# A change to a kernel

A Trainium2 kernel in raw Bass. Each change is traced through the code before it is run; then its result is given, and at the end why.

## The inputs

From the reference program:

~~~python
kernel_name = 'mk_gnn_ffn_d1_gnn_r8_32ab7c'
~~~

The reference program's inputs, by name, type and shape:

~~~text
x: float32 [12500, 256]
src: int32 [212500]
dst: int32 [212500]
L0_gnn_W_layer: float32 [256, 256]
L0_gnn_b_layer: float32 [256]
L0_gnn_w_a1: float32 [1, 256]
L0_gnn_b_a1: float32 [1]
L0_gnn_w_a2: float32 [1, 256]
L0_gnn_b_a2: float32 [1]
L0_ffn_W_gat: float32 [256, 16]
L0_ffn_att_src: float32 [4, 4]
L0_ffn_att_dst: float32 [4, 4]
L0_ffn_b_gat: float32 [16]
L0_ffn_ln_gamma: float32 [16]
L0_ffn_ln_beta: float32 [16]
L0_ffn_W1: float32 [4, 256, 512]
L0_ffn_b1: float32 [4, 512]
L0_ffn_W2: float32 [4, 512, 256]
L0_ffn_b2: float32 [4, 256]
L0_ffn_edge_index: int32 [2, 131072]
~~~

## The kernel

This version passes the check below. Parts that the changes do not touch are left out, as marked.

~~~python
from contextlib import ExitStack, contextmanager
import numpy as np
import concourse.bass as bass
from concourse import mybir
FP32 = mybir.dt.float32
I32 = mybir.dt.int32
BF16 = mybir.dt.bfloat16
ALU = mybir.AluOpType
ACT = mybir.ActivationFunctionType
AX = mybir.AxisListType
P = 128
NODES = 12500
D = 256
TILES = -(-NODES // P)
PADDED = TILES * P
LAST = NODES - (TILES - 1) * P
# ... lines 17 to 20 left out
HE = HEADS * EXPERTS
# ... lines 22 to 27 left out
GW_IN = 24
ROW = D + 1
U = 16
class Graph:
    def __init__(self, edges, step_unit):
# ... lines 33 to 35 left out
        self.steps = U * -(-(self.tiles + TILES - 1) // U)
        self.jj = -(-(self.cols + TILES) // P)
        self.q = self.jj * P
GNN = Graph(212500, U)
CHUNKS = -(-GNN.steps // P)
LAST_STEPS = GNN.steps - (CHUNKS - 1) * P
CHUNK_ASKS, CHUNK_DONE = 10, 62
EXP_FIRST, EXP_EVERY, EXP_MEANWHILE = 36, 7, 11
GATE = Graph(131072, U)
class Tally:
# ... lines 46 to 48 left out
    def add(self, ins, k=1):
        ins.then_inc(self.sem, k)
# ... lines 51 to 59 left out
def loop(eng, count, *tallies):
    starts, made = [t.n for t, _ in tallies], [t.made for t, _ in tallies]
    with eng.Fori(0, count) as i:
# ... lines 63 to 84 left out
def program(nc, a, out, consts):
    ctx = ExitStack()
    with ctx:
# ... lines 88 to 94 left out
        stash = dram("stash", (GNN.steps // 8, P, 8, D))
        x1_rows = dram("x1_rows", (PADDED, D))
        xT_tiles = dram("xT_tiles", (TILES, P, 2 * P))
        gate_table = dram("gate_table", (PADDED, GW_IN))
        y_rows = dram("y_rows", (PADDED, EXPERTS * D))
        gate_blocks = dram("gate_blocks", (P, GATE.jj), I32)
        gate_blocks_f = dram("gate_blocks_f", (1, GATE.q))
        last_steps = dram("last_steps", (TILES, 1), I32)
        R1 = sb("R1", [P, GATE.q * GW_IN])
        WK = sb("WK", [P, 17552])
        FK = sb("FK", [P, GATE.q])
        FI = sb("FI", [P, GATE.q])
        S, E, A = WK[:, 0:4112], WK[:, 4112:11792], WK[:, 11792:17552]
        sort_bufs = [S[:, 0:W], S[:, W:2 * W]]
        spare = E[:, 0:1024]
        XR = R1[:, 0:TILES * D].rearrange("p (t d) -> p t d", d=D)
        ACC = R1[:, 0:TILES * 257].rearrange("p (t d) -> p t d", d=257)
        G = R1[:, :].rearrange("p (q w) -> p q w", w=GW_IN)
        KS = A[:, 0:GNN.q]
        GI, SC = A[:, GNN.q:2 * GNN.q], A[:, 2 * GNN.q:3 * GNN.q]
        ident, iota_row = sb("ident", [P, P]), sb("iota_row", [P, P])
        signs, part_id = sb("signs", [P, 8]), sb("part_id", [P, 1])
        stat = sb("stat", [P, TILES, 2])
        rstd, shift = sb("rstd", [P, TILES]), sb("shift", [P, TILES])
        eps = sb("eps", [P, 1])
        att, att_prod = sb("att", [P, 2, HE]), sb("att_prod", [P, 2, HE])
        gate_w = sb("gate_w", [P, 2, GW_IN])
        idx_slots = sb("idx_slots", [P, U], I32)
        waited = sb("waited", [P, 1 + 2 * GNN.steps // U])
        ones_row = sb("ones_row", [1, P])
        state = sb("state", [1, 4])
        joined, factor = sb("joined", [1, 2]), sb("factor", [P, 4])
        joined_block = sb("joined_block", [1, 1], I32)
        step_blocks = sb("step_blocks", [1, P], I32)
        col, row, carry = sb("col", [P, 2]), sb("row", [1, 2 * P]), sb("carry", [1, P + 1])
        ccol = sb("ccol", [P, 1])
        ps = ctx.enter_context(nc.psum_tensor("ps", [P, 8 * 512], FP32))
        nb = A[:, GNN.q:]
        xn = [nb[:, s * 256:(s + 1) * 256] for s in range(2)]
        xT = [nb[:, 512 + s * 256:768 + s * 256] for s in range(2)]
        lin = [nb[:, 1024 + s * 258:1024 + (s + 1) * 258] for s in range(2)]
# ... lines 136 to 139 left out
        proj = nb[:, 2400:2916].rearrange("p (k n) -> p k n", k=2)
        bias_row = nb[0:1, 2916:3174]
        bn = E[:, 1024:1024 + 6 * TILES].rearrange("p (t s) -> p t s", s=6)
        psT = [ps[:, 2048 + s * 512:2048 + s * 512 + 256] for s in range(2)]
        psL = [ps[:, 3072 + s * 512:3072 + s * 512 + 258] for s in range(2)]
# ... lines 145 to 150 left out
        xn_ready, xn_turned, xT_ready = sem("xn_ready"), sem("xn_turned"), sem("xT_ready")
        lin_ready, lin_copied = sem("lin_ready"), sem("lin_copied")
        rows_out = [sem(f"rows_out{s}") for s in range(2)]
# ... lines 154 to 157 left out
        landed = [sem(f"landed{s}") for s in range(U)]
        rows_kept = sem("rows_kept")
        blocks_ready = sem("blocks_ready")
# ... lines 161 to 172 left out
        y_ready, y_copied = sem("y_ready"), sem("y_copied")
        y_out = [sem(f"y_out{s}") for s in range(2)]
        exp_ready, exp_done = sem("exp_ready"), sem("exp_done")
        agg_ready, agg_done = sem("agg_ready"), sem("agg_done")
        messages_ready, high_ready, rest_ready = sem("messages_ready"), sem("high_ready"), sem("rest_ready")
        middle_ready, low_ready = sem("middle_ready"), sem("low_ready")
        gate_in, gates_need = sem("gate_in"), sem("gates_need")
        fin_in = [sem(f"fin_in{s}") for s in range(4)]
        fin_ready = sem("fin_ready")
        fin_out = [sem(f"fin_out{s}") for s in range(4)]
        block = ctx.enter_context(nc.Block())
        NP2 = TILES // 2
        GATE_KEPT = 2 * GATE.steps // U
        GNN_HOTS = GNN.steps
        f_scan = [WK[:, i * GATE.q:(i + 1) * GATE.q] for i in range(13)]
        R1_FREE = TILES * 257
        first_rows = R1[:, R1_FREE:R1_FREE + U * ROW].rearrange("p (s w) -> p s w", w=ROW)
        gbuf = [v.rearrange("p (s w) -> p s w", w=257) for v in
                (S[:, 0:U * 257], E[:, 2048:2048 + U * 257])]
        hot = E[:, 0:U * P].rearrange("p (s n) -> p s n", n=P)
        c_scan = [R1[:, R1_FREE + U * ROW + i * P:R1_FREE + U * ROW + (i + 1) * P] for i in range(8)]
        c_scan += [E[:, 6160 + i * P:6160 + (i + 1) * P] for i in range(8)]
        c_keys, c_scores, c_rows, c_weights = c_scan[12:16]
        gate_slots = WK[:, 16400:16400 + U * GW_IN].rearrange("p (s w) -> p s w", w=GW_IN)
        xin = [E[:, 4096 + s * 1792:4096 + (s + 1) * 1792].rearrange("p (t d) -> p t d", d=D)
               for s in range(2)]
        SEVEN = 7
        SEVENS = TILES // SEVEN
        norm7 = [S[:, s * 2048:s * 2048 + SEVEN * D] for s in range(2)]
        xT7 = [A[:, s * 2048:s * 2048 + SEVEN * D] for s in range(2)]
        table7 = [E[:, s * 512:s * 512 + SEVEN * GW_IN] for s in range(2)]
        ps7 = [ps[:, 2048 + s * 512:2048 + s * 512 + SEVEN * GW_IN] for s in range(2)]
        w1 = WK[:, 0:4096].rearrange("p (k f) -> p k f", k=2)
        w2 = WK[:, 4096:8192].rearrange("p (c d) -> p c d", d=D)
        hidT = WK[:, 8192:10240].rearrange("p (s f n) -> p s f n", s=2, f=4)
        xe = WK[:, 10240:11264].rearrange("p (s t k n) -> p s t k n", s=2, t=2, k=2)
# ... lines 209 to 215 stand in the diff
        rest = WK[:, 17120:17440].rearrange("p (h s w) -> p h s w", h=2, w=20)
        def tiles_of(first, n):
            return WK[:, first:first + TILES * n].rearrange("p (t n) -> p t n", n=n)
        sums, agg, squares = tiles_of(6400, 20), tiles_of(8400, HE), tiles_of(10000, HE)
        den, scores, gates, beaten = (tiles_of(11600 + 400 * i, 4) for i in range(4))
        mu, var = WK[:, 13200:13200 + TILES], WK[:, 13300:13300 + TILES]
        gat_bias, gamma, beta = (WK[:, 13400 + HE * i:13400 + HE * (i + 1)] for i in range(3))
        yin = R1[:, 0:4096].rearrange("p (s n) -> p s n", s=4)
        x1in, mixed = (R1[:, 4096 + 1024 * i:5120 + 1024 * i].rearrange("p (s n) -> p s n", s=4) for i in range(2))
        GROUPS = TILES // 2
        @block.sync
        def _(sp):
            for dst_, src_ in ((ident, consts["ident"]), (iota_row, consts["iota_row"]),
                               (signs, consts["signs"]), (part_id, consts["part_id"])):
                sp.dma_start(dst_[:, :], src_).then_inc(consts_in, 16)
            sp.wait_ge(filled, 4)
            def load_keys(rows, cols, parts):
                n = rows.shape[0] // parts
                r, c = (sort_bufs[i].bitcast(I32) for i in range(2))
                sp.dma_start(r[0:parts, 0:n], rows.rearrange("(p c) -> p c", p=parts)).then_inc(keys_in, 16)
# ... lines 236 to 238 left out
            x_tiles = a["x"][0:(TILES - 1) * P, :].rearrange("(t p) d -> p t d", p=P)
            for c in range(7):
                n = 14 if c < 6 else 13
                sp.dma_start(XR[:, 14 * c:14 * c + n, :], x_tiles[:, 14 * c:14 * c + n, :]).then_inc(x_in[c], 16)
            sp.dma_start(XR[0:LAST, TILES - 1, :], a["x"][(TILES - 1) * P:, :]).then_inc(x_in[6], 16)
# ... lines 244 to 249 left out
            sp.dma_start(bias_row[0:1, 0:D], a["b_layer"].rearrange("(o n) -> o n", o=1)).then_inc(w_in, 16)
            for i, name in enumerate(("b_a2", "b_a1")):
                sp.dma_start(ba[:, i:i + 1], a[name].rearrange("(o n) -> o n", o=1)).then_inc(w_in, 16)
            def rows(table, width, base, pair):
                for s in range(2):
                    sp.wait_ge(lin_copied, base + pair * 2 + s + 1)
                    sp.dma_start(table[bass.ds((pair * 2 + s) * P, P), :], lin[s][:, 0:width]).then_inc(rows_out[s], 16)
                    if table is h_table:
                        sp.dma_start(table[bass.ds((pair * 2 + s) * P + PADDED, P), :],
                                     lin[s][:, 1:1 + width]).then_inc(rows_out[s], 16)
            with sp.Fori(0, NP2) as i:
# ... lines 261 to 264 left out
            for w, name in enumerate(("att_src", "att_dst")):
                sp.dma_start(att[:, w, :], a[name].rearrange("h e -> (h e)").partition_broadcast(P)).then_inc(gate_w_in, 16)
# ... lines 267 to 273 left out
            with sp.Fori(1, GNN.steps // 32) as i:
# ... lines 275 to 277 left out
            sp.wait_ge(summed, GNN.steps)
            for s in range(2):
                sp.dma_start(xin[s], x_tiles[:, 7 * s:7 * s + 7, :]).then_inc(xg_in[s], 16)
            with sp.Fori(0, 5) as i:
# ... lines 282 to 288 left out
            sp.dma_start(xin[1][0:LAST, 6, :], a["x"][(TILES - 1) * P:, :]).then_inc(xg_last, 16)
# ... lines 290 to 294 left out
            with sp.Fori(0, SEVENS // 2) as i:
# ... lines 296 to 313 left out
            sp.dma_start(b2_all.rearrange("p e d -> p (e d)"),
                         a["b2"].rearrange("e d -> (e d)").partition_broadcast(P)).then_inc(weights_in, 16)
            def load_xe(g, s):
                sp.dma_start(xe[:, s].rearrange("p t k n -> p t (k n)"),
                             xT_tiles[bass.ds(g * 2, 2), :, :].rearrange("t p n -> p t n")).then_inc(xe_in[s], 16)
            def store_y(g, s):
                sp.dma_start(y_rows[bass.ds(g * 2 * P, 2 * P), :].rearrange("(t p) n -> p t n", p=P),
                             ystage[:, s].rearrange("p t e d -> p t (e d)")).then_inc(y_out[s], 16)
            load_xe(0, 0)
            load_xe(1, 1)
            def next_group(g, s, load):
                sp.wait_ge(y_copied, (g + 1) * EXPERTS)
                store_y(g, s)
                if load:
                    load_xe(g + 2, s)
            with sp.Fori(0, GROUPS // 2 - 1) as i:
                for s in range(2):
                    next_group(i * 2 + s, s, True)
            next_group(GROUPS - 3, 0, True)
            next_group(GROUPS - 2, 1, False)
            next_group(GROUPS - 1, 0, False)
            sp.wait_ge(blocks_ready, 1)
            sp.dma_start(gate_blocks, f_scan[11][:, 0:GATE.jj].bitcast(I32)).then_inc(gate_in, 16)
            sp.wait_ge(gate_in, 16)
            sp.dma_start(f_scan[12][0:1, :].bitcast(I32), gate_blocks.rearrange("p (o j) -> o (p j)", o=1)).then_inc(gate_in, 16)
# ... lines 339 to 354 stand in the diff
            def load_mix(t, s):
                sp.dma_start(yin[:, s, :], y_rows[bass.ds(t * P, P), :]).then_inc(fin_in[s], 16)
                sp.dma_start(x1in[:, s, :], x1_rows[bass.ds(t * P, P), :]).then_inc(fin_in[s], 16)
            for s in range(4):
                load_mix(s, s)
            with sp.Fori(0, 23) as i:
                for s in range(4):
                    sp.wait_ge(fin_out[s], 16 * (i + 1))
                    load_mix(4 * i + 4 + s, s)
            for s in range(2):
                sp.wait_ge(fin_out[s], 16 * 24)
                load_mix(96 + s, s)
        @block.gpsimd
        def _(pool):
            r, c = (sort_bufs[i].bitcast(I32) for i in range(2))
            pool.memset(waited[:, :], 0.0)
            pool.memset(r, PAD_ROW).then_inc(filled, 1)
            pool.memset(c, 0).then_inc(filled, 1)
            pool.memset(XR[:, TILES - 1, :], 0.0).then_inc(filled, 2)
            staged = Tally(idx_staged, 2 + 2 * GNN.steps // U)
            def hold(n):
                pool.tensor_tensor(waited[:, bass.ds(n, 1)] if not isinstance(n, int) else waited[:, n:n + 1], waited[:, 0:1], waited[:, 0:1], ALU.add)
            kept = Tally(rows_kept)
# ... lines 378 to 382 left out
            def gather_resident(g, table, idx, slot, dest):
                turns = g.steps // U
                base = slots_used[0]
                def keep(i, h):
# ... lines 387 to 389 left out
                def stage(i, h):
                    pool.wait_ge(idx_staged, staged.add(pool.tensor_copy(
                        idx_slots[:, 8 * h:8 * h + 8], idx[:, bass.ds(i * U + 8 * h, 8)])))
# ... lines 393 to 397 left out
                with loop(pool, turns - 1, (staged, 2), (kept, 2)) as i:
                    for h in range(2):
                        pool.wait_ge(rows_kept, keep(i, h))
                        stage(i + 1, h)
                for h in range(2):
                    keep(turns - 1, h)
                slots_used[0] += turns
            for s in range(2):
                pool.wait_ge(rows_out[s], 32 * NP2)
            def first_half(i, h, first):
                pool.wait_ge(idx_staged, 2 * i + h + 1)
                if not first:
# ... lines 410 to 416 left out
            with pool.Fori(1, GNN.steps // U) as i:
                for h in range(2):
                    first_half(i, h, False)
            slots_used[0] += GNN.steps // U
# ... lines 421 to 423 left out
            pool.wait_ge(norm_ready, TILES)
            pool.memset(R1[:, GATE.steps * GW_IN:], 0.0)
            gather_resident(GATE, gate_table, FI.bitcast(I32),
                            lambda h: gate_slots[:, 8 * h:8 * h + 8, :],
                            lambda i, h: G[:, bass.ds(i * U + 8 * h, 8), :])
            def rest_of(i, h):
                pool.wait_ge(high_ready, 2 * i + h + 1)
                pool.tensor_tensor(rest[:, h], G[:, bass.ds(i * U + 8 * h, 8), 0:20], parts[:, h, :, 0, :],
# ... lines 432 to 434 left out
                pool.tensor_tensor(parts[:, h, :, 2, :], rest[:, h], parts[:, h, :, 1, :],
                                   ALU.subtract).then_inc(low_ready, 1)
            rest_of(0, 0)
            with pool.Fori(0, GATE.steps // U) as i:
                low(i, 0)
                rest_of(i, 1)
                low(i, 1)
                rest_of(i + 1, 0)
        @block.scalar
        def _(act):
            act.wait_ge(stat_ready, 1)
            act.activation(rstd[:, :], stat[:, :, 1], ACT.Sqrt, bias=eps[:, :]).then_inc(std_ready, 1)
            for k in range(4):
                act.wait_ge(prep_turned, 4)
                act.copy(proj[:, k % 2, (k // 2) * P:(k // 2 + 1) * P], ps[:, 2048 + k * P:2048 + (k + 1) * P]).then_inc(prep_copied, 1)
            act.wait_ge(prep_turned, 5)
            for kd in range(2):
                act.copy(proj[:, kd, D:D + 2], ps[:, 2560 + 2 * kd:2562 + 2 * kd]).then_inc(prep_copied, 1)
            act.copy(bias_row[0:1, D:D + 2], ps[0:1, 3072:3074]).then_inc(prep_copied, 1)
            act.wait_ge(std_ready, 2)
# ... lines 455 to 481 stand in the diff
            def gathered(i):
                for h in range(2):
                    for s in range(8 * h, 8 * h + 8):
                        act.wait_ge(landed[s], (i + 1) * 16)
                    act.dma_start(stash[bass.ds(2 * i + h, 1)].rearrange("o p s d -> p (o s) d"),
                                  first_rows[:, 8 * h:8 * h + 8, 0:D]).then_inc(stashed[h], 16)
                    act.copy(SC[:, bass.ds(i * U + 8 * h, 8)],
                             first_rows[:, 8 * h:8 * h + 8, D]).then_inc(a_kept, 1)
                    stage(i + 1, h)
            def chunk_exps(c):
                act.wait_ge(exp_ready, c + 1)
                act.activation(c_scan[11], c_scan[11], ACT.Exp)
                act.activation(joined[0:1, 0:1], joined[0:1, 0:1], ACT.Exp).then_inc(exp_done, 1)
            for h in range(2):
                stage(0, h)
            with act.Fori(0, EXP_FIRST) as i:
                gathered(i)
            with act.Fori(0, EXP_MEANWHILE) as c:
                chunk_exps(c)
                with act.Fori(0, EXP_EVERY) as i:
                    gathered(c * EXP_EVERY + EXP_FIRST + i)
            with act.Fori(EXP_FIRST + EXP_MEANWHILE * EXP_EVERY, GNN.steps // U) as i:
                gathered(i)
            with act.Fori(EXP_MEANWHILE, CHUNKS) as c:
# ... lines 506 to 509 left out
            def normalise_seven(g, s, first):
                if not first:
                    act.wait_ge(norm_turned, 4 * g - 4)
                for z in range(SEVEN):
                    normalise(norm7[s][:, z * D:(z + 1) * D], ACC, g * SEVEN + z).then_inc(norm_ready, 1)
            def keep_table(g, s, i):
                act.wait_ge(table_summed, g + 1)
                if i is not None:
                    act.wait_ge(table_out[s], i * 16)
                act.copy(table7[s], ps7[s]).then_inc(table_ready, 1)
# ... lines 520 to 525 left out
            with act.Fori(1, SEVENS // 2 - 1) as i:
# ... lines 527 to 533 left out
            def gelu(n, e, first):
                if not first:
# ... lines 536 to 542 left out
            with act.Fori(1, GROUPS) as g:
                for e in range(EXPERTS):
                    gelu(g * EXPERTS + e, e, False)
            for hd in range(HEADS):
                act.wait_ge(exp_ready, CHUNKS + 1 + hd)
                act.activation(f_scan[10], f_scan[9], ACT.Exp).then_inc(exp_done, 1)
            act.wait_ge(messages_ready, 1)
            def high(i, h, first=False):
                if not first:
                    act.wait_ge(agg_ready, 2 * i + h - 1)
                act.copy(parts[:, h, :, 0, :], G[:, bass.ds(i * U + 8 * h, 8), 0:20]).then_inc(high_ready, 1)
            def middle(i, h):
                act.wait_ge(rest_ready, 2 * i + h + 1)
                act.copy(parts[:, h, :, 1, :], rest[:, h]).then_inc(middle_ready, 1)
# ... lines 557 to 561 left out
            with act.Fori(1, GATE.steps // U) as i:
# ... lines 563 to 570 left out
            def store(t, s, rows=P):
                act.wait_ge(fin_ready, t + 1)
                o = out[bass.ds(t * P, P), :] if rows == P else out[(TILES - 1) * P:, :]
                act.dma_start(o, mixed[0:rows, s, :]).then_inc(fin_out[s], 16)
            with act.Fori(0, 24) as i:
# ... lines 576 to 582 left out
        def _(dve):
            done, ask = Tally(dve_done), Tally(to_turn)
            def link(ins, tally=None):
                tally = tally or done
                dve.wait_ge(tally.sem, tally.add(ins))
# ... lines 588 to 591 left out
            dve.memset(ones_row[:, :], 1.0).then_inc(dve_done, 1)
            done.local = 2
            dve.wait_ge(consts_in, 64)
            for c in range(7):
                dve.wait_ge(x_in[c], 16 if c < 6 else 32)
                with loop(dve, 2, (done, 7)) as i:
                    for s in range(7):
                        t = 14 * c + 7 * i + s
                        done.add(dve.bn_stats(bn[:, bass.ds(t, 1), :].rearrange("p o s -> p (o s)"),
                                              XR[:, bass.ds(t, 1), :].rearrange("p o d -> p (o d)")))
# ... lines 602 to 616 left out
            dve.engine_nop().then_inc(stat_ready, 1)
# ... lines 618 to 620 left out
            dve.tensor_add(bias_row[0:1, D:D + 2], bias_row[0:1, D:D + 2], ba).then_inc(proj_ready, 1)
            def sort(g):
                cur = [0]
                n = g.edges // (HEADER_PARTS if g is GNN else P)
                parts = HEADER_PARTS if g is GNN else P
                r, c = (sort_bufs[i].bitcast(I32) for i in range(2))
# ... lines 627 to 677 left out
            def spread(g, keys):
# ... lines 679 to 682 left out
                bufs = [E[:, i * g.q:(i + 1) * g.q].bitcast(I32) for i in range(4)]
                cu, at = keys.bitcast(I32), -1
                for bit in range(6, -1, -1):
# ... lines 686 to 692 left out
                    o = new if bit else keys.bitcast(I32)
# ... lines 694 to 701 left out
            def gather_index(g, keys, dest, scratch, last):
                k_int = keys.bitcast(I32)
                e0, e1, e2 = (scratch[:, i * g.q:(i + 1) * g.q].bitcast(I32) for i in range(3))
                link(dve.tensor_scalar(e0, k_int, LOW, None, ALU.bitwise_and))
                link(dve.tensor_scalar(e1, k_int, 14, LOW, ALU.logical_shift_right, ALU.bitwise_and))
                link(dve.tensor_scalar(e2, e0, 0, None, ALU.is_equal))
                link(dve.tensor_scalar(e1, e1, 1 + PADDED if g is GNN else 1, None, ALU.add))
                link(dve.tensor_tensor(e1, e1, e2, ALU.mult))
                link(dve.tensor_tensor(e0, e0, e1, ALU.add))
                last(dve.tensor_scalar(dest.bitcast(I32), e0, -1, 0, ALU.add, ALU.max))
            for s in range(2):
                dve.wait_ge(rows_out[s], 32 * NP2)
            gather_index(GNN, KS, GI, E, lambda ins: ins.then_inc(idx_ready, 1))
            link(dve.memset(SC[:, GNN.steps:], 0.0))
            r, c = (sort_bufs[i].bitcast(I32) for i in range(2))
# ... lines 717 to 720 left out
            sort(GATE)
            spread(GATE, FK[:, :])
            gather_index(GATE, FK[:, :], FI[:, :], E, link)
            dve.wait_ge(gate_w_in, 48)
            for w in range(2):
                link(dve.tensor_tensor(att_prod[:, :, :], gate_w[:, :, 0:HE], att[:, w:w + 1, :].broadcast_to([P, 2, HE]), ALU.mult))
                link(dve.tensor_reduce(gate_w[:, :, HE + 4 * w:HE + 4 * w + 4],
                                       att_prod[:, :, :].rearrange("p k (h e) -> p k h e", e=EXPERTS), AX.X, ALU.add))
            dve.engine_nop().then_inc(gate_w_ready, 1)
# ... lines 730 to 732 left out
            def seg_scan(res, d0, d1, op0, op1, neutral, reverse=False, state=None):
# ... lines 734 to 736 left out
                link(dve.tensor_reduce(col[:, 1:2], d0, AX.X, ALU.min))
# ... lines 738 to 741 left out
                if state is None:
# ... lines 743 to 746 left out
                link(dve.tensor_tensor_scan(v(o), v(row[:, P:2 * P]), v(row[:, 0:P]),
                                            neutral if state is None else state, op0, op1), ask)
                if state is not None:
                    link(dve.tensor_copy(state, carry[0:1, P:P + 1]))
                answer()
                link(dve.tensor_copy(ccol[:, :], ps[:, 0:1]))
                link(dve.tensor_tensor_scan(v(res), v(d0), v(d1), ccol[:, :], op0, op1))
# ... lines 754 to 762 left out
            def block_of_steps(g, keys_f, dest, tmp):
                link(dve.tensor_reduce(tmp[:, 0:g.jj], keys_f.rearrange("p (j n) -> p j n", n=P), AX.X, ALU.max))
                link(dve.tensor_scalar(tmp[:, 0:g.jj].bitcast(I32), tmp[:, 0:g.jj].bitcast(I32), 21, 127,
                                       ALU.logical_shift_right, ALU.bitwise_and))
                dve.tensor_scalar(dest[:, 0:g.jj].bitcast(I32), tmp[:, 0:g.jj].bitcast(I32), TILES - 1, None,
                                  ALU.min).then_inc(blocks_ready, 1)
            def marks_of(g, kf, tmp, head, edge, reset, nhead, reset_next):
                link(dve.tensor_scalar(tmp.bitcast(I32), kf.bitcast(I32), TAG | LOW, None, ALU.bitwise_and))
                link(dve.tensor_scalar(head, tmp, TAG_FLOAT, None, ALU.is_equal))
                link(dve.tensor_scalar(edge, tmp, TAG_FLOAT, None, ALU.is_gt if g is GNN else ALU.is_ge))
# ... lines 773 to 802 left out
            dve.engine_nop().then_inc(ones_set, 1)
            done.add(dve.memset(R1[:, 0:TILES * 257], 0.0))
# ... lines 805 to 809 left out
            def chunk_weights(c, kept):
# ... lines 811 to 813 left out
                link(dve.tensor_scalar(T1.bitcast(I32), c_keys.bitcast(I32), 14, 127,
                                       ALU.logical_shift_right, ALU.bitwise_and))
                link(dve.tensor_copy(c_rows, T1.bitcast(I32)))
                last_key = state[0:1, 3:4]
                link(dve.tensor_scalar(joined_block[:, :], last_key.bitcast(I32), 14, 127,
                                       ALU.logical_shift_right, ALU.bitwise_and))
                link(dve.tensor_copy(joined[0:1, 1:2], joined_block[:, :]))
                link(dve.tensor_scalar(joined_block[:, :], last_key.bitcast(I32), 21, 127,
# ... lines 822 to 825 left out
                link(dve.tensor_scalar(T1.bitcast(I32), KF.bitcast(I32), TAG | LOW, None, ALU.bitwise_and))
                done.add(dve.tensor_scalar(HD, T1, TAG_FLOAT, None, ALU.is_equal))
                done.add(dve.tensor_scalar(ED, T1, TAG_FLOAT, None, ALU.is_gt))
                link(dve.tensor_reduce(col[:, 0:1], KF, AX.X, ALU.max))
# ... lines 830 to 837 left out
                link(dve.tensor_scalar(step_blocks[:, :], row[0:1, 0:P].bitcast(I32), 21, 127,
                                       ALU.logical_shift_right, ALU.bitwise_and))
                link(dve.tensor_reduce(row[0:1, P:P + 1], row[0:1, 0:P], AX.X, ALU.max))
                link(dve.tensor_tensor(last_key, last_key, row[0:1, P:P + 1], ALU.max))
                link(dve.tensor_scalar(step_blocks[:, :], step_blocks[:, :], TILES - 1, None, ALU.min))
# ... lines 843 to 848 left out
                link(dve.tensor_tensor(factor[:, 2:3], part_id[:, :], factor[:, 1:2], ALU.is_equal))
# ... lines 850 to 852 left out
                _, (b,) = nc.values_load_multi_w_load_instructions(
                    joined_block[0:1, 0:1], engines=[mybir.EngineType.DVE], min_val=0, max_val=TILES - 1)
# ... lines 855 to 857 left out
            def one_hot(i, s):
                hots.add(dve.tensor_scalar(hot[:, s, :], iota_row[:, :], c_rows[:, bass.ds(i * U + s, 1)],
                                           c_weights[:, bass.ds(i * U + s, 1)], ALU.is_equal, ALU.mult))
            def add_turn(c, i, more):
                _, blocks = nc.values_load_multi_w_load_instructions(
                    step_blocks[0:1, bass.ds(i * U, U)],
                    engines=[mybir.EngineType.DVE], min_val=0, max_val=TILES - 1,
                    skip_runtime_bounds_check_because="the blocks are masked and clamped to 0..TILES - 1")
                for h in range(2):
                    for s in range(8):
                        b = blocks[8 * h + s]
                        dve.wait_ge(summed, c * P + i * U + 8 * h + s + 1)
# ... lines 870 to 875 left out
            def chunk(c, turns, kept):
# ... lines 877 to 879 left out
                with loop(dve, turns - 1, (hots, U), (adds, U)) as i:
                    add_turn(c, i, True)
                add_turn(c, turns - 1, False)
            with loop(dve, CHUNKS - 1, (done, CHUNK_DONE), (ask, CHUNK_ASKS), (back, CHUNK_ASKS), (hots, P), (adds, P)) as c:
                chunk(c, P // U, (c + 1) * 2 * P // U)
            chunk(CHUNKS - 1, LAST_STEPS // U, 2 * GNN.steps // U)
            rden = E[:, 3970:3970 + TILES]
# ... lines 887 to 907 left out
            dve.engine_nop().then_inc(stat_ready, 1)
            scales(3)
            def keep_turned(g, s, i):
                if i is not None:
# ... lines 912 to 918 left out
                keep_turned(s, s, None)
            with dve.Fori(1, SEVENS // 2) as i:
                for s in range(2):
                    keep_turned(2 * i + s, s, i)
            dve.wait_ge(weights_in, 16 * 5)
            ys = Tally(y_copied)
            def y_copy(n, e, s):
                dve.wait_ge(y_ready, n + 1)
                ys.add(dve.tensor_tensor(ystage[:, s, :, e, :],
                                         ps[:, 2048 + e * 512:2560 + e * 512].rearrange("p (t d) -> p t d", t=2),
                                         b2_all[:, e:e + 1, :].broadcast_to([P, 2, D]), ALU.add))
            for g in range(2):
                for e in range(EXPERTS):
                    y_copy(g * EXPERTS + e, e, g)
            with loop(dve, GROUPS // 2 - 1, (ys, 8)) as i:
                for s in range(2):
                    dve.wait_ge(y_out[s], 16 * (i + 1))
                    for e in range(EXPERTS):
                        y_copy((2 * i + 2 + s) * EXPERTS + e, e, s)
            dve.wait_ge(y_out[0], 16 * (GROUPS // 2))
# ... lines 939 to 960 stand in the diff
                link(dve.engine_nop(), ask)
                to_scan(GATE, fVD)
                attention(0.2, fH, fE, fRS, fNH, fRN, fVD, fVS, fVD, fV2, fMF, fMB, fT1, fX, CHUNKS + 1 + hd)
                answer()
                link(dve.tensor_copy(G[:, :, HE + hd].rearrange("p (k j) -> p j k", j=GATE.jj),
                                     ps[:, 0:GATE.q].rearrange("p (j k) -> p j k", k=P)),
                     ask if hd < HEADS - 1 else None)
            for hd in range(HEADS):
# ... lines 969 to 983 stand in the diff
                rows = FK[:, bass.ds(i * U + 8 * h, 8)].rearrange("p (s o) -> p s o", o=1)
                hots2.add(dve.tensor_tensor(plain_hot[:, 8 * h:8 * h + 8, :], iota_row[:, :].rearrange("p (o n) -> p o n", o=1)
                                            .broadcast_to([P, 8, P]), rows.broadcast_to([P, 8, P]), ALU.is_equal))
            def keep_sums(i, h):
                dve.wait_ge(agg_ready, 2 * i + h + 1)
                dve.tensor_reduce(G[:, bass.ds(i * U + 8 * h, 8), 0:20],
                                  ps[:, h * 512:h * 512 + 480].rearrange("p (s k w) -> p s w k", k=3, w=20),
                                  AX.X, ALU.add).then_inc(agg_done, 1)
            dve.engine_nop().then_inc(agg_done, 2)
            plain_hots(0, 0)
            plain_hots(0, 1)
            turns = GATE.steps // U
            with loop(dve, turns - 1, (hots2, 2)) as i:
                for h in range(2):
                    keep_sums(i, h)
                    plain_hots(i + 1, h)
            for h in range(2):
                keep_sums(turns - 1, h)
            dve.wait_ge(agg_done, 2 * turns + 2)
            for w in range(20):
                ch = G[:, 0:GATE.steps, w]
                link(dve.tensor_tensor_scan(ch, keep[:, 0:GATE.steps], ch, 0.0, ALU.mult, ALU.add))
            dve.wait_ge(gate_in, 96)
            with loop(dve, TILES // 7, (done, 7)) as i:
                _, lasts = nc.values_load_multi_w_load_instructions(
                    last_row[0:1, bass.ds(i * 7, 7)], engines=[mybir.EngineType.DVE],
                    min_val=0, max_val=GATE.steps - 1)
                for s in range(7):
                    done.add(dve.tensor_copy(sums[:, bass.ds((i * 7 + s), 1), :].rearrange("p o w -> p (o w)"),
                                             R1[:, bass.ds(lasts[s] * GW_IN, 20)]))
            dve.wait_ge(dve_done, done.n)
            dve.wait_ge(gates_need, 48)
            link(dve.tensor_scalar(den, sums[:, :, HE:HE + 4], 1e-16, None, ALU.add))
            link(dve.reciprocal(den, den))
            for hd in range(HEADS):
                link(dve.tensor_tensor(agg[:, :, hd * 4:hd * 4 + 4], sums[:, :, hd * 4:hd * 4 + 4],
                                       den[:, :, hd:hd + 1].broadcast_to([P, TILES, 4]), ALU.mult))
            def per_score(v):
                return v.rearrange("p (o n) -> p o n", o=1).broadcast_to([P, TILES, HE])
            link(dve.tensor_tensor(agg, agg, per_score(gat_bias), ALU.add))
            link(dve.tensor_reduce(mu, agg, AX.X, ALU.add))
            link(dve.tensor_scalar(mu, mu, 1.0 / HE, None, ALU.mult))
            mu3 = mu.rearrange("p (t o) -> p t o", o=1).broadcast_to([P, TILES, HE])
            link(dve.tensor_tensor(agg, agg, mu3, ALU.subtract))
            link(dve.tensor_tensor(squares, agg, agg, ALU.mult))
            link(dve.tensor_reduce(var, squares, AX.X, ALU.add))
# ... lines 1030 to 1033 left out
            link(dve.tensor_tensor(agg, agg, per_score(gamma), ALU.mult))
            link(dve.tensor_tensor(agg, agg, per_score(beta), ALU.add))
            link(dve.tensor_reduce(scores, agg.rearrange("p t (h e) -> p t e h", e=EXPERTS), AX.X, ALU.add))
# ... lines 1037 to 1044 left out
            link(dve.tensor_reduce(mu, scores, AX.X, ALU.max))
            mu4 = mu.rearrange("p (t o) -> p t o", o=1).broadcast_to([P, TILES, EXPERTS])
# ... lines 1047 to 1050 left out
            link(dve.tensor_reduce(mu, beaten, AX.X, ALU.add))
            link(dve.reciprocal(mu, mu))
            link(dve.tensor_tensor(gates, beaten, mu4, ALU.mult))
            dve.engine_nop().then_inc(blocks_ready, 1)
# ... lines 1055 to 1066 left out
                for s in range(4):
                    mix(4 * i + s, s, i + 1)
            for s in range(2):
                mix(96 + s, s, 25)
        @block.tensor
        def _(pe):
            asked = Tally(to_turn)
            def asked_for():
                pe.wait_ge(to_turn, asked.pass_by())
            pe.wait_ge(consts_in, 64)
            pe.wait_ge(w_in, 16 * 7)
            pe.wait_ge(dve_done, 2)
            for k in range(4):
                kd, kn = k % 2, k // 2
                pe.transpose(ps[:, 2048 + k * P:2048 + (k + 1) * P], w_nat[:, kn, kd * P:(kd + 1) * P],
                             ident[:, :]).then_inc(prep_turned, 1)
            for kd in range(2):
                for kn in range(2):
                    pe.matmul(ps[:, 2560 + 2 * kd:2562 + 2 * kd], w_nat[:, kn, kd * P:(kd + 1) * P], wa[:, kn, :],
                              start=kn == 0, stop=kn == 1)
            for kn in range(2):
# ... lines 1088 to 1113 stand in the diff
                    for i in range(16):
                        ins = pe.transpose(ps[:, i * P:(i + 1) * P], sort_bufs[c][:, i * P:(i + 1) * P], ident[:, :])
                        if i in (7, 15):
                            ins.then_inc(turned, 1)
            def turn(source, g):
                asked_for()
                v = source.rearrange("p (k j) -> p j k", j=g.jj)
                for j in range(g.jj):
                    ins = pe.transpose(ps[:, j * P:(j + 1) * P], v[:, j, :], ident[:, :])
                ins.then_inc(turned, 1)
            def turn_back(source, g):
                asked_for()
                for j in range(g.jj):
                    ins = pe.transpose(ps[:, j * P:(j + 1) * P], source[:, j * P:(j + 1) * P], ident[:, :])
                ins.then_inc(turned, 1)
            def carries():
                asked_for()
                pe.transpose(ps[0:1, 0:P], col[:, 0:1], ident[:, :])
                pe.transpose(ps[0:1, P:2 * P], col[:, 1:2], ident[:, :]).then_inc(turned, 1)
            def carry_back(first):
                asked_for()
                pe.matmul(ps[:, 0:1], carry[0:1, first:first + P], ident[0:1, 0:1],
                          start=True, stop=True).then_inc(turned, 1)
            def first_flags():
                asked_for()
                pe.transpose(ps[0:1, 0:P], col[:, 0:1], ident[:, :]).then_inc(turned, 1)
# ... lines 1140 to 1146 left out
            def chunk(c, turns):
                asked_for()
                pe.transpose(ps[:, 0:P], c_keys, ident[:, :])
                pe.transpose(ps[:, 512:512 + P], c_scores, ident[:, :]).then_inc(turned, 1)
# ... lines 1151 to 1153 left out
                pe.transpose(ps[:, 0:P], c_scan[11], ident[:, :])
                pe.matmul(ps[:, 512:514], ones_row[:, :], joined[:, :], start=True, stop=True).then_inc(turned, 1)
                with pe.Fori(0, turns) as i:
                    for s in range(32):
# ... lines 1158 to 1162 left out
                        pe.matmul(ps[:, (s % 8) * 512:(s % 8) * 512 + 257], hot[:, s % U, :],
                                  gbuf[s // U][:, s % U, :], start=True, stop=True).then_inc(summed, 1)
# ... lines 1165 to 1168 left out
            pe.wait_ge(added, GNN.steps + 8)
            def turn_seven(g, s, first):
                for z in range(SEVEN):
                    if not first and z % 2 == 0:
                        pe.wait_ge(xT7_ready, 4 * g - 4 + z // 2 + 1)
                    pe.wait_ge(norm_ready, g * SEVEN + z + 1)
                    for k in range(2):
                        part = slice(z * D + k * P, z * D + (k + 1) * P)
                        ins = pe.transpose(ps[:, part], norm7[s][:, part], ident[:, :])
                    if z % 2 or z == SEVEN - 1:
                        ins.then_inc(norm_turned, 1)
            def project_seven(g, s, first):
                pe.wait_ge(xT7_ready, 4 * g + 4)
                if not first:
                    pe.wait_ge(table_ready, g - 1)
                for z in range(SEVEN):
                    for k in range(2):
                        ins = pe.matmul(ps7[s][:, z * GW_IN:(z + 1) * GW_IN],
                                        xT7[s][:, z * D + k * P:z * D + (k + 1) * P], gate_w[:, k, :],
                                        start=k == 0, stop=k == 1)
                ins.then_inc(table_summed, 1)
# ... lines 1190 to 1194 left out
            with pe.Fori(1, SEVENS // 2 - 1) as i:
# ... lines 1196 to 1203 left out
            def hidden(n, e, s, first):
                for f in range(4):
                    if not first:
                        pe.wait_ge(gelu_done, (n - 2) * 4 + (f | 1) + 1)
                    for k in range(2):
                        ins = pe.matmul(ps[:, (e % 2) * 1024 + f * 256:(e % 2) * 1024 + (f + 1) * 256],
                                        w1[:, k, e * HID + f * P:e * HID + (f + 1) * P],
                                        xe[:, s, :, k, :], start=k == 0, stop=k == 1)
                    ins.then_inc(hid_ready, 1)
            def outputs(n, e, first):
                pe.wait_ge(gelu_done, (n + 1) * 4)
                if not first:
                    pe.wait_ge(y_copied, n - 3)
                for t in range(2):
                    for f in range(4):
                        ins = pe.matmul(ps[:, 2048 + e * 512 + t * 256:2048 + e * 512 + (t + 1) * 256],
                                        hidT[:, e % 2, f, t * P:(t + 1) * P], w2[:, 4 * e + f, :],
                                        start=f == 0, stop=f == 3)
                ins.then_inc(y_ready, 1)
            def group(g, s, first_group, i=None):
                for e in range(EXPERTS):
# ... lines 1225 to 1227 left out
                    elif i is not None:
# ... lines 1229 to 1235 left out
            with pe.Fori(1, GROUPS // 2) as i:
# ... lines 1237 to 1239 left out
            turn(FK[:, :], GATE)
            first_flags()
            for hd in range(HEADS):
                turn(G[:, :, HE + hd], GATE)
                turn(G[:, :, HE + 4 + hd], GATE)
                attention_turns()
                turn_back(f_scan[10], GATE)
            with pe.Fori(0, GATE.steps // U) as i:
                for h in range(2):
# ... lines 1249 to 1251 left out
                    for s in range(8):
                        ins = pe.matmul(ps[:, h * 512 + s * 60:h * 512 + (s + 1) * 60], plain_hot[:, 8 * h + s, :],
                                        parts[:, h, s].rearrange("p k w -> p (k w)"), start=True, stop=True)
                    ins.then_inc(agg_ready, 1)
def shape_constants():
# ... lines 1257 to 1260 left out
    return {
        "ident": np.eye(P, dtype=np.float32),
        "iota_row": np.tile(part.astype(np.float32), (P, 1)),
        "signs": signs.astype(np.float32),
        "part_id": part.astype(np.float32)[:, None],
# ... lines 1266 to 1284 left out
~~~

## The check

Each version is built for the chip and then run in the instruction-level simulator with its race detector on. The run must end, and the outputs must be finite and agree with the reference within bounds. A version can fail by a data race, a semaphore race, a deadlock, NaN or inf, wrong values, a read of memory that it has not written, or a refusal by the build. The simulator fills memory that was never written with NaN and refuses most reads of bytes that still belong to an earlier tile.

## Change 1, to the kernel above

~~~diff
--- before.py
+++ after.py
@@ -209,7 +209,7 @@
         ystage = WK[:, 11264:15360].rearrange("p (s t e d) -> p s t e d", s=2, t=2, e=EXPERTS)
         b2_all = WK[:, 15360:16384].rearrange("p (e d) -> p e d", e=EXPERTS)
         b1_cols = sb("b1_cols", [P, 16])
-        keep, block_rows = f_scan[11], f_scan[12]
+        keep, block_rows = FI, f_scan[12]
         last_col, last_row = sb("last_col", [P, 1], I32), sb("last_row", [1, TILES], I32)
         plain_hot = E[:, 0:U * P // 2].bitcast(BF16).rearrange("p (s n) -> p s n", n=P)
         parts = WK[:, 16640:17120].bitcast(BF16).rearrange("p (h s k w) -> p h s k w", h=2, k=3, w=20)
@@ -339,16 +339,16 @@
             sp.wait_ge(blocks_ready, 2)
             sp.dma_start(gate_blocks_f, f_scan[11][0:1, :]).then_inc(gate_in, 16)
             sp.wait_ge(gate_in, 48)
+            sp.dma_start(block_rows, gate_blocks_f[0, :].partition_broadcast(P)).then_inc(gate_in, 16)
             sp.wait_ge(blocks_ready, 3)
-            sp.dma_start(block_rows, gate_blocks_f[0, :].partition_broadcast(P)).then_inc(gate_in, 16)
-            sp.wait_ge(blocks_ready, 4)
-            for ap_, name in ((gat_bias, "b_gat"), (gamma, "ln_gamma"), (beta, "ln_beta")):
-                sp.dma_start(ap_, a[name].partition_broadcast(P)).then_inc(gates_need, 16)
             sp.dma_start(last_steps, last_col[0:TILES, :],
                          allow_slow_non_contiguous=True).then_inc(gate_in, 16)
             sp.wait_ge(gate_in, 80)
             sp.dma_start(last_row[:, :], last_steps.rearrange("t o -> o t"),
                          allow_slow_non_contiguous=True).then_inc(gate_in, 16)
+            sp.wait_ge(blocks_ready, 4)
+            for ap_, name in ((gat_bias, "b_gat"), (gamma, "ln_gamma"), (beta, "ln_beta")):
+                sp.dma_start(ap_, a[name].partition_broadcast(P)).then_inc(gates_need, 16)
             for s in range(2):
                 sp.wait_ge(y_out[s], 16 * (GROUPS // 2 + (1 - s)))
             sp.wait_ge(blocks_ready, 5)
@@ -455,27 +455,31 @@
             def normalise(dest, src, t):
                 return act.activation(dest, src[:, bass.ds(t, 1), 0:D].rearrange("p o d -> p (o d)"), ACT.Identity,
                                       bias=shift[:, bass.ds(t, 1)], scale=rstd[:, bass.ds(t, 1)])
-            def pair(i, first):
+            def norm_x(t, s, first=False):
+                if not first:
+                    act.wait_ge(xn_turned, t - 1)
+                normalise(xn[s], XR, t).then_inc(xn_ready, 1)
+            def keep_xT(t, s, first=False):
+                act.wait_ge(xn_turned, t + 1)
+                if not first:
+                    act.wait_ge(lin_ready, t - 1)
+                act.copy(xT[s], psT[s]).then_inc(xT_ready, 1)
+            def keep_lin(t, s, i=None):
+                act.wait_ge(lin_ready, t + 1)
+                if i is not None:
+                    act.wait_ge(rows_out[s], i * 32)
+                act.copy(lin[s], psL[s]).then_inc(lin_copied, 1)
+            norm_x(0, 0, True); norm_x(1, 1, True); keep_xT(0, 0, True)
+            norm_x(2, 0); keep_xT(1, 1, True); keep_lin(0, 0)
+            norm_x(3, 1); keep_xT(2, 0); keep_lin(1, 1)
+            with act.Fori(1, NP2 - 1) as i:
                 for s in range(2):
-                    t = i * 2 + s
-                    if not first:
-                        act.wait_ge(xn_turned, t - 1)
-                    normalise(xn[s], XR, t).then_inc(xn_ready, 1)
-                for s in range(2):
-                    t = i * 2 + s
-                    act.wait_ge(xn_turned, t + 1)
-                    if not first:
-                        act.wait_ge(lin_ready, t - 1)
-                    act.copy(xT[s], psT[s]).then_inc(xT_ready, 1)
-                for s in range(2):
-                    t = i * 2 + s
-                    act.wait_ge(lin_ready, t + 1)
-                    if not first:
-                        act.wait_ge(rows_out[s], i * 32)
-                    act.copy(lin[s], psL[s]).then_inc(lin_copied, 1)
-            pair(0, True)
-            with act.Fori(1, NP2) as i:
-                pair(i, False)
+                    norm_x(2 * i + 2 + s, s)
+                    keep_xT(2 * i + 1 + s, 1 - s)
+                    keep_lin(2 * i + s, s, i)
+            keep_xT(TILES - 1, 1)
+            keep_lin(TILES - 2, 0, NP2 - 1)
+            keep_lin(TILES - 1, 1, NP2 - 1)
             act.wait_ge(idx_ready, 1)
             def stage(i, h):
                 act.copy(idx_slots[:, 8 * h:8 * h + 8], GI.bitcast(I32)[:, bass.ds(i * U + 8 * h, 8)]).then_inc(idx_staged, 1)
@@ -939,22 +943,30 @@
             for e in range(EXPERTS):
                 y_copy((GROUPS - 1) * EXPERTS + e, e, 0)
             fKF, fH, fE, fRS, fRN, fNH, fVS, fVD, fV2, fT1, fX, fMF, fMB = f_scan
-            dve.wait_ge(rows_kept, GATE_KEPT)
             for s in range(2):
                 dve.wait_ge(y_out[s], 16 * (GROUPS // 2 + (1 - s)))
             link(dve.engine_nop(), ask)
             to_scan(GATE, fKF)
             marks_of(GATE, fKF, fT1, fH, fE, fRS, fNH, fRN)
             block_of_steps(GATE, fKF, fMF, fMB)
-            link(dve.tensor_scalar(FI[:, :].bitcast(I32), FK[:, :].bitcast(I32), 14, 127,
+            link(dve.tensor_scalar(fX.bitcast(I32), FK[:, :].bitcast(I32), 14, 127,
                                    ALU.logical_shift_right, ALU.bitwise_and))
-            link(dve.tensor_copy(FK[:, :], FI[:, :].bitcast(I32)))
+            link(dve.tensor_copy(FK[:, :], fX.bitcast(I32)))
             dve.wait_ge(gate_in, 32)
             link(dve.tensor_copy(fMF[0:1, :], fMB[0:1, :].bitcast(I32)))
             link(dve.tensor_tensor_scan(fMB[0:1, :], fMF[0:1, :], fMF[0:1, :], 0.0, ALU.max, ALU.max))
             link(dve.tensor_copy(fMF[0:1, :], fMB[0:1, :]))
             dve.engine_nop().then_inc(blocks_ready, 1)
-            dve.wait_ge(gate_in, 48)
+            dve.wait_ge(gate_in, 64)
+            n = GATE.steps
+            upto = fX[:, 0:n]
+            link(dve.tensor_scalar(upto, block_rows[:, 0:n], part_id[:, :], None, ALU.is_le))
+            link(dve.tensor_reduce(ccol[:, :], upto, AX.X, ALU.add))
+            link(dve.tensor_scalar(last_col[:, :], ccol[:, :], -1.0, None, ALU.add))
+            dve.engine_nop().then_inc(blocks_ready, 1)
+            dve.wait_ge(rows_kept, GATE_KEPT)
+            link(dve.memset(keep[:, 0:1], 0.0))
+            link(dve.tensor_tensor(keep[:, 1:n], block_rows[:, 1:n], block_rows[:, 0:n - 1], ALU.is_equal))
             link(dve.engine_nop(), ask)
             for hd in range(HEADS):
                 to_scan(GATE, fVS)
@@ -969,15 +981,6 @@
                 part = G[:, :, hd * 4:hd * 4 + 4]
                 link(dve.tensor_tensor(part, part, G[:, :, HE + hd:HE + hd + 1].broadcast_to([P, GATE.q, 4]), ALU.mult))
             dve.engine_nop().then_inc(messages_ready, 1)
-            dve.engine_nop().then_inc(blocks_ready, 1)
-            dve.wait_ge(gate_in, 64)
-            n = GATE.steps
-            link(dve.memset(keep[:, 0:1], 0.0))
-            link(dve.tensor_tensor(keep[:, 1:n], block_rows[:, 1:n], block_rows[:, 0:n - 1], ALU.is_equal))
-            upto = f_scan[10][:, 0:n]
-            link(dve.tensor_scalar(upto, block_rows[:, 0:n], part_id[:, :], None, ALU.is_le))
-            link(dve.tensor_reduce(ccol[:, :], upto, AX.X, ALU.add))
-            link(dve.tensor_scalar(last_col[:, :], ccol[:, :], -1.0, None, ALU.add))
             dve.engine_nop().then_inc(blocks_ready, 1)
             hots2 = Tally(hot_ready, hots.n)
             def plain_hots(i, h):
@@ -1088,26 +1091,29 @@
                 ins = pe.matmul(ps[0:1, 3072:3074], bcol[:, kn:kn + 1], wa[:, kn, :], start=kn == 0, stop=kn == 1)
             ins.then_inc(prep_turned, 1)
             pe.wait_ge(proj_ready, 1)
-            def pair(i, first):
+            def turn_x(t, s, first=False):
+                pe.wait_ge(xn_ready, t + 1)
+                if not first:
+                    pe.wait_ge(xT_ready, t - 1)
+                for k in range(2):
+                    ins = pe.transpose(psT[s][:, k * P:(k + 1) * P], xn[s][:, k * P:(k + 1) * P], ident[:, :])
+                ins.then_inc(xn_turned, 1)
+            def project_x(t, s, first=False):
+                pe.wait_ge(xT_ready, t + 1)
+                if not first:
+                    pe.wait_ge(lin_copied, t - 1)
+                for k in range(2):
+                    pe.matmul(psL[s], xT[s][:, k * P:(k + 1) * P], proj[:, k, :], start=k == 0, stop=False)
+                pe.matmul(psL[s], ones_row[:, :], bias_row[:, :], start=False, stop=True).then_inc(lin_ready, 1)
+            turn_x(0, 0, True); turn_x(1, 1, True)
+            project_x(0, 0, True); turn_x(2, 0); project_x(1, 1, True)
+            with pe.Fori(1, NP2 - 1) as i:
                 for s in range(2):
-                    t = i * 2 + s
-                    pe.wait_ge(xn_ready, t + 1)
-                    if not first:
-                        pe.wait_ge(xT_ready, t - 1)
-                    for k in range(2):
-                        ins = pe.transpose(psT[s][:, k * P:(k + 1) * P], xn[s][:, k * P:(k + 1) * P], ident[:, :])
-                    ins.then_inc(xn_turned, 1)
-                for s in range(2):
-                    t = i * 2 + s
-                    pe.wait_ge(xT_ready, t + 1)
-                    if not first:
-                        pe.wait_ge(lin_copied, t - 1)
-                    for k in range(2):
-                        pe.matmul(psL[s], xT[s][:, k * P:(k + 1) * P], proj[:, k, :], start=k == 0, stop=False)
-                    pe.matmul(psL[s], ones_row[:, :], bias_row[:, :], start=False, stop=True).then_inc(lin_ready, 1)
-            pair(0, True)
-            with pe.Fori(1, NP2) as i:
-                pair(i, False)
+                    turn_x(2 * i + 1 + s, 1 - s)
+                    project_x(2 * i + s, s)
+            turn_x(TILES - 1, 1)
+            project_x(TILES - 2, 0)
+            project_x(TILES - 1, 1)
             def sort_turns():
                 for c in turn_buffers():
                     asked_for()
~~~

### Trace

1. The hunks in order.
 - `keep` moves from `f_scan[11]` to `FI`; `block_rows` stays `f_scan[12]` (WK).
 - Sync: the `block_rows` broadcast goes ahead of `blocks_ready` 3; `last_steps` and `last_row` follow 3; the gate constants follow 4.
 - Scalar: `pair` becomes the pipelined `norm_x`, `keep_xT`, `keep_lin` (`xn`, `xT`, `lin`, PSUM banks 4 to 7).
 - Vector: the early `dve.wait_ge(rows_kept, GATE_KEPT)` is removed and put after the scan of blocks; the row shift uses `fX`, not `FI`; `last_col` and `keep` are computed before the attention.
 - Vector: the old block after `messages_ready` goes, leaving one `blocks_ready` increment.
 - Tensor: `pair` becomes `turn_x` and `project_x`.

2. Scalar and Tensor pipeline, with NP2 = 49 and TILES = 98.
 - Scalar order is n0 n1 x0 n2 x1 l0 n3 x2 l1, then for i = 1: n4 x3 l2 n5 x4 l3. At i = 47: n96 x95 l94 n97 x96 l95. The tail is x97 l96 l97, so each of 0..97 appears once.
 - Tensor order is t0 t1 p0 t2 p1, then i = 1: t3 p2 t4 p3. At i = 47: t95 p94 t96 p95. The tail is t97 p96 p97. Complete as well.
 - Slots: `keep_xT(2 * i + 1 + s, 1 - s)` gives tile 3 slot 1 and tile 4 slot 0, the parity of the tile. `turn_x(2 * i + 1 + s, 1 - s)` agrees.

3. Can these two streams block each other?
 - x0 needs t0, which needs n0. n2 needs `xn_turned` 1. x1 needs t1. l0 needs p0, which needs x0.
 - n3 needs `xn_turned` 2. x2 needs t2 (n2 and `xT_ready` 1) and `lin_ready` 1. l1 needs p1, which needs x1.
 - t3 needs n3 and `xT_ready` 2. p2 needs x2 and `lin_copied` 1. x3 needs t3 and `lin_ready` 2. Every wait points to earlier work.
 - Steady state, tile 50: n50 needs `xn_turned` 49, so t48 has completed; p50 needs `lin_copied` 49, so l48 has. There is no cycle.

4. Are slots reused safely here?
 - `xn[s]` is rewritten after t-2 was transposed (`xn_turned` t-1), and `psT[s]` after x(t-2) (`xT_ready` t-1). `xT[s]` is rewritten after p(t-2) (`lin_ready` t-1), and `psL[s]` after l(t-2).
 - `lin[s]` for tile 2i+s waits `rows_out[s]` at 32*i, which covers i earlier pairs of stores. The tail waits 32*48.
 - Each engine pair meets on one bank only through these waits: `psT` is banks 4 and 5, `psL` 6 and 7. The pipeline closes.

5. Semaphore counts for the gate part.
 - `blocks_ready`: 1 from `block_of_steps`, 2 after the block scan, 3 after `last_col`, 4 after `messages_ready`, 5 at the gates. Sync waits 1, 2, 3, 4, 5 in that order.
 - `gate_in`: 16 `gate_blocks`, 32 reload, 48 `gate_blocks_f`, 64 `block_rows`, 80 `last_steps`, 96 `last_row`. Vector waits 64 before reading `block_rows`, and Sync sends `last_steps` only after `blocks_ready` 3, which follows that. No two of these DMAs share the count in flight. The counts agree.

6. Does the attention destroy data now computed ahead of it? It is passed `fMF, fMB, fT1, fX`, and `fMB` is `block_rows`.
 - `block_rows` is read for `upto` and for `keep`, both before the attention. The later scan reads `keep[:, 0:GATE.steps]`, in `FI`, and the loads after it read `last_row`. `gat_bias` and the others at WK 13400 lie in `fX` and are loaded after `blocks_ready` 4, past the last `fX` read. This closes.

7. Is `FI` free when `keep` is written? Its readers are the GATE gather's `pool.tensor_copy(idx_slots..., idx[...])`. The `memset` of `keep` follows `dve.wait_ge(rows_kept, GATE_KEPT)`, and the last `keep(turns - 1, h)` comes after the last `stage`, which is itself waited for through `idx_staged`. This closes.

8. What else did the early `rows_kept` wait guard? Until it, the gather may still use `gate_slots = WK[:, 16400:16400 + U * GW_IN]`, columns 16400 to 16783. `f_scan` is WK too, thirteen pieces of GATE.q.
 - GATE.q is a multiple of 128. `c_scan` needs R1 up to 25186 + 4112 + 1024 = 30322 columns, and R1 has 24 * q, so q is at least 1264. 13 * q must fit in 17552, so q is at most 1350. Hence q = 1280.
 - `f_scan[12]` is WK 15360 to 16639. It shares columns 16400 to 16639 with `gate_slots`, that is slots 0 to 9 of 16.

9. Who writes that overlap before the moved wait?
 - `block_of_steps(GATE, fKF, fMF, fMB)` uses only `tmp[:, 0:g.jj]`, 10 columns. No overlap.
 - `sp.dma_start(f_scan[12][0:1, :].bitcast(I32), ...)` writes all 1280 columns of partition 0, so 1040 to 1279 fall on slots 0 to 9.
 - `tensor_tensor_scan(fMB[0:1, :], ...)` writes the same columns again.
 - `sp.dma_start(block_rows, ...partition_broadcast(P))` writes them on all 128 partitions.
 - All three come before the new place of `dve.wait_ge(rows_kept, GATE_KEPT)`. In the printed order, Sync waits only `blocks_ready` 1 and `gate_in` 16 ahead of the first.

10. Does another chain order the gather first?
 - Vector arrives through `y_out`, the end of the expert work. That work follows `xe` loads, `hid_ready`, `gelu_done` and `y_copied`; none of the printed waits names `rows_kept` or the gather's landings.
 - Tensor's `turn(FK[:, :], GATE)` waits only what was asked. The Pool stream starts the gather after `norm_ready` TILES and goes on alone; its buffer sits just past `b2_all` (ending at 16384), consistent with running beside the experts.
 - Some Sync, Pool, Vector and Tensor lines are left out; the printed ones show no such order.

11. What meets what? The gather DMAs write `gate_slots` and Pool's keep copies read it into G, while the Sync DMA writes the same bytes. The Trainium skill's DMA page says nothing orders DMAs across the 16 engines and that the completion semaphore is the ordering a kernel author has; no such wait stands here. Both a write/write and a write/read pair are therefore unordered. Bytes overwritten in a slot would also put block numbers in G, and gathered rows could spoil `block_rows`.

12. Weighing. The pipeline rewrite, the counts, `FI` and the attention's scratch all close. The removed early wait leaves `f_scan[12]` and `gate_slots` sharing 240 columns with no order, met first at the reload into `f_scan[12][0:1, :]`. A race detector sees this whatever the timing, ahead of any wrong value at the output. The forecast is a data race.

Verdict before the run: it fails with a data race (chance of passing: 7 in 100).

### Result

The version failed with a data race.

~~~text
RaceCondition: Single-core race (core 0)
WRITE(WK) without proper synchronization with prior op READ(WK) which is Pool instruction #3791, but this WRITE is only synchronized with Pool instructions through #8. The current op is SDMA packets on HWDGE queue of SP (qSPDynamicHW) engines 0 (#610 on engine 0).
Prior Instruction I-812 :  PL TensorCopy wait:S[landed7]>=3088 out=[dt.float32@R1_set+29184:[[30720, 128], [1, 192]]] in=[dt.float32@WK_set+16400:[[17552, 128], [1, 192]]]  update:S[rows_kept]++1
Current Instruction I-376 :  SP DMACopy wait:S[gate_in]>=16 out=[dt.int32@WK_set+15360:[[17552, 1], [1, 1280]]] in=[dt.int32@gate_blocks_set:[[1280, 1], [1, 1280]]] queue=qSPDynamicHW mode=Copy oob_is_err=True cce_op=AluOpType.bypass single_packet=False ant_dge_precooked=True  update:S[gate_in]+=16
~~~

## Trying a fix

Steps 8 and 9 found this: `SP DMACopy` I-376 writes WK 15360 to 16639 while Pool's I-812 reads `gate_slots` at 16400. Starting `gate_slots` at 16640 ends the overlap; `parts` there is first written after `messages_ready`, behind the moved `rows_kept` wait.

~~~diff
--- before.py
+++ after.py
@@ -194,5 +194,5 @@
         c_scan += [E[:, 6160 + i * P:6160 + (i + 1) * P] for i in range(8)]
         c_keys, c_scores, c_rows, c_weights = c_scan[12:16]
-        gate_slots = WK[:, 16400:16400 + U * GW_IN].rearrange("p (s w) -> p s w", w=GW_IN)
+        gate_slots = WK[:, 16640:16640 + U * GW_IN].rearrange("p (s w) -> p s w", w=GW_IN)
         xin = [E[:, 4096 + s * 1792:4096 + (s + 1) * 1792].rearrange("p (t d) -> p t d", d=D)
                for s in range(2)]
~~~

The 384 columns now run from 16640 to 17023, past `f_scan[12]` and inside `parts`, short of `rest` at 17120. The reload, the scan and the broadcast no longer meet the gather. Scalar fills `parts` only after `messages_ready`, which follows all counted keeps. No count or space total changes. The remaining risk is a left-out user of those columns, or a second fault that the first one hid; a pass is likely. Chance of passing: 88 in 100.

The patched version passed the check.

The run confirms that the new place of `gate_slots` removes the reported overlap and that no second fault stood behind it in the simulator; the patched version was not run on a chip. It is a cure: the bytes are disjoint, with no wait added and no part of the change given up. Putting `dve.wait_ge(rows_kept, GATE_KEPT)` back ahead of `block_of_steps` would also order the pair, but would hold that work behind the gather again.

## Why change 1 failed

The deciding rule is this: when two engines or DMA queues touch the same bytes and at least one of them writes, they need disjoint places or something that orders them, such as a chain of waits. Before the change, the early `rows_kept` wait stood ahead of `block_of_steps`, whose `blocks_ready` increment releases Sync, so the reload followed the gather through Vector. With the wait moved, the reload could overwrite gathered rows on a chip before Pool copies them, since no wait ties that DMA to the gather; no chip run shows the damage.

The trace in hindsight. Steps 8 and 9 decided it, and the result confirms q = 1280 through the printed shape 1280.

Step 9: "uses only `tmp[:, 0:g.jj]`" is false; `block_of_steps` also reads `keys_f` and writes `dest[:, 0:g.jj]`, both outside `gate_slots`. Step 9: "Sync waits only `blocks_ready` 1 and `gate_in` 16" is false; earlier Sync waits such as `y_copied` stand ahead, though none printed concerns `rows_kept`.

Step 10 rested partly on left-out lines; the result settles that doubt, as no unseen chain orders the pair. Step 6 could not see inside `attention`; the patched version, with the same code there, settles it for the simulator.

To carry over. When a wait is moved later, list every buffer of the awaited work, not just the one the moved lines use, and check its byte range against each access, DMAs on other queues included, that now runs before the wait. An overlap in which either side writes needs disjoint places or another order.
